# A change to a kernel

A Trainium2 kernel in Tile. Each change is traced through the code before it is run; then its result is given, and at the end why.

## The inputs

From the reference program:

~~~python
kernel_name = 'mk_macaron_d1_jaxref_r8_b676f5'
~~~

The reference program's inputs, by name, type and shape:

~~~text
L0_attn_x: float32 [8, 1024, 128]
L0_attn_W_q: float32 [512, 128]
L0_attn_W_k: float32 [512, 128]
L0_attn_W_v: float32 [128, 128]
L0_attn_W_alpha_w: float32 [512, 128]
L0_attn_W_alpha_b: float32 [512]
L0_attn_W_o: float32 [128, 128]
L0_ffn_q_node_w: float32 [15, 128]
L0_ffn_q_node_b: float32 [15]
L0_ffn_q_w1: float32 [16, 128, 64]
L0_ffn_q_b1: float32 [16, 64]
L0_ffn_q_w2: float32 [16, 64, 128]
L0_ffn_q_b2: float32 [16, 128]
L0_ffn_k_node_w: float32 [15, 128]
L0_ffn_k_node_b: float32 [15]
L0_ffn_k_w1: float32 [16, 128, 64]
L0_ffn_k_b1: float32 [16, 64]
L0_ffn_k_w2: float32 [16, 64, 128]
L0_ffn_k_b2: float32 [16, 128]
L0_ffn_v_node_w: float32 [15, 128]
L0_ffn_v_node_b: float32 [15]
L0_ffn_v_w1: float32 [16, 128, 64]
L0_ffn_v_b1: float32 [16, 64]
L0_ffn_v_w2: float32 [16, 64, 128]
L0_ffn_v_b2: float32 [16, 128]
~~~

## The kernel

This version passes the check below. Lines that stand in the diff are not repeated here, as marked.

~~~python
import math
from contextlib import ExitStack
import concourse.bass as bass
import concourse.tile as tile
from concourse import mybir
from concourse.bass import ds
from concourse._compat import with_exitstack
F32 = mybir.dt.float32
F32R = mybir.dt.float32r
F16 = mybir.dt.float16
BF16 = mybir.dt.bfloat16
I32 = mybir.dt.int32
AF = mybir.ActivationFunctionType
ALU = mybir.AluOpType
AX = mybir.AxisListType
PSUM = bass.MemoryType.PSUM
DRAM = bass.MemoryType.DRAM
PE = mybir.EngineType.PE
SP = mybir.EngineType.SP
P = 128
D = 128
S = 1024
TB = S // P
GB = 2
GT = GB * TB
NP = 3
NL = 16
HW = 64
NLP = NP * NL
NT = GT + NL - 1
NH = 8
DH = 64
EPS_LN = 1e-5
ONE_EPS = 1.0 + 1e-8
NEG = -3.0e38
# ... lines 36 to 43 stand in the diff
    nc = tc.nc
    x_in, out = a["x"], a["out"]
    NG = NB // GB
    NTOK = NB * TB
    def pool(name, bufs, **kw):
        return ctx.enter_context(tc.tile_pool(name=name, bufs=bufs, **kw))
    cp = pool("const", 1)
    drp = pool("dram", 1, space=DRAM)
# ... lines 52 to 68 stand in the diff
    nc.vector.memset(epsc, EPS_LN)
    nodew = cp.tile([P, NLP], F32, name="nodew")
    nodeb = cp.tile([NLP, 1], F32, name="nodeb")
    b1s = cp.tile([NLP, HW], F32, name="b1s")
    w2 = cp.tile([P, NLP * D], F32, name="w2")
    w1d = drp.tile([NLP * P, 2 * HW], F16, name="w1d")
    nc.sync.dma_start(nodew, a["nodew"])
    nc.sync.dma_start(nodeb, a["nodeb"])
    nc.sync.dma_start(b1s, a["b1"])
    nc.vector.memset(w2[HW:P, :], 0.0)
    nc.sync.dma_start(w2[: HW + 1, :], a["w2"])
    nc.vector.tensor_scalar_mul(nodew, nodew, 1.0 / XS)
    with tc.tile_pool(name="prep", bufs=1) as pp:
        w1 = pp.tile([P, NLP, HW], F32, name="w1")
        nc.sync.dma_start(w1, a["w1"].rearrange("l d h -> d l h"))
        amax = pp.tile([P, 1], F32, name="amax")
        nc.vector.tensor_reduce(amax, w1, AX.XY, ALU.max, apply_absolute_value=True)
        gmax = pp.tile([P, 1], F32, name="gmax")
        from concourse import bass_isa
        nc.gpsimd.partition_all_reduce(gmax, amax, P, bass_isa.ReduceOp.max)
        nc.vector.tensor_scalar_max(gmax, gmax, 2.0**-60)
        p2 = pp.tile([P, 1], F32, name="p2")
        nc.vector.tensor_scalar(p2.bitcast(I32), gmax.bitcast(I32), 0x7F800000, None, ALU.bitwise_and)
        sw = pp.tile([P, 1], F32, name="sw")
        nc.vector.reciprocal(sw, p2)
        nc.vector.tensor_scalar_mul(sw, sw, 2.0**14)
        w1s = pp.tile([P, NLP, HW], F32, name="w1s")
        nc.vector.tensor_scalar(w1s, w1, sw, None, ALU.mult)
        w1hl = pp.tile([P, NLP, 2, HW], F16, name="w1hl")
        nc.scalar.copy(w1hl[:, :, 0, :], w1s)
        nc.vector.tensor_tensor(w1hl[:, :, 1, :], w1s, w1hl[:, :, 0, :], ALU.subtract)
        nc.sync.dma_start(
            w1d.rearrange("(l p) f -> p l f", p=P), w1hl.rearrange("p l k h -> p l (k h)")
        )
        nc.vector.tensor_scalar(b1s, b1s, sw[:NLP], XS, ALU.mult, ALU.mult)
        isw = pp.tile([P, 1], F32, name="isw")
        nc.vector.tensor_scalar_mul(isw, p2, 2.0**-14 / XS)
        nc.vector.memset(isw[HW:P], 1.0)
        nc.vector.tensor_scalar(w2[:, : 2 * NL * D], w2[:, : 2 * NL * D], isw, None, ALU.mult)
        nc.vector.tensor_scalar(w2[:, 2 * NL * D :], w2[:, 2 * NL * D :], isw, 0.5, ALU.mult, ALU.mult)
# ... lines 109 to 117 stand in the diff
        nc.sync.dma_start(wf, a["wqka"].rearrange("k d h -> d k h"))
# ... lines 119 to 124 stand in the diff
        nc.sync.dma_start(bf[32:33, :], a["ba"])
        bh = pp.tile([P, NH * DH], F32R, name="bh")
        nc.vector.tensor_copy(bh, bf)
        nc.vector.tensor_copy(bal, bf)
        nc.vector.tensor_tensor(bal[32:64, :], bf[32:64, :], bh[32:64, :].bitcast(F32), ALU.subtract)
        of = pp.tile([P, P], F32, name="of")
        nc.vector.memset(of, 0.0)
        nc.vector.memset(of[0:1, :], 1.0)
        nc.vector.memset(of[32:33, :], 1.0)
        nc.vector.tensor_copy(onel, of)
    NSETS = 2
    xsd = [[drp.tile([NT * P, 2 * D], F16, name=f"xsd{s}{p}") for p in range(NP)] for s in range(NSETS)]
    ysd = [[drp.tile([NT * P, D], F32, name=f"ysd{s}{p}") for p in range(NP)] for s in range(NSETS)]
    zero = cp.tile([P, 2 * D], F16, name="zero")
    nc.vector.memset(zero, 0.0)
    for s in range(NSETS):
        for p in range(NP):
            nc.scalar.dma_start(
# ... lines 143 to 149 stand in the diff
        nc.vector.memset(h[HW : HW + 1, :], 1.0)
    hid_n = [0]
    sm = pool("small", 4)
    lnp = pool("ln", 2)
    rtp = pool("route", 2)
    ffp = pool("ff", 2)
    wp = pool("w1", 8)
    ynp = pool("yn", 1)
    atp = pool("att", 1)
    at2 = pool("att2", 2)
    sbp = pool("stb", 1)
# ... lines 161 to 168 stand in the diff
        for i in range(TB):
            nc.vector.bn_stats(st[:, i, :], x_sb[:, b * TB + i, :])
            nc.vector.bn_aggr(mv[:, i, :], st[:, i, :])
        ve = lnp.tile([P, TB], F32, name=f"ve{w}")
        nc.vector.tensor_scalar_add(ve, mv[:, :, 1], EPS_LN)
        r = lnp.tile([P, TB], F32, name=f"r{w}")
        nc.scalar.activation(r, ve, AF.Ln)
        nc.scalar.activation(r, r, AF.Exp, scale=-0.5)
        t = lnp.tile([P, TB], F32, name=f"t{w}")
        for _ in range(2):
            nc.vector.tensor_tensor(t, r, r, ALU.mult)
            nc.vector.tensor_tensor(t, t, ve, ALU.mult)
            nc.vector.tensor_scalar(t, t, -0.5, 1.5, ALU.mult, ALU.add)
            nc.vector.tensor_tensor(r, r, t, ALU.mult)
        return mv, r
    sorted_ = {}
    def ffn_sort(g, st_):
        oh = rtp.tile([P, GT, NLP], BF16, name="oh")
        xhs = []
        for bi in range(GB):
            b = g * GB + bi
# ... lines 190 to 196 stand in the diff
                xs = lnp.tile([P, 4, D], F32, name="xs")
                for i in range(4):
                    t = hf * 4 + i
                    nc.vector.tensor_scalar(
                        xs[:, i, :], x_sb[:, b * TB + t, :], mv[:, t, 0:1], rx[:, t : t + 1], ALU.subtract, ALU.mult
                    )
                xhh = xh[:, hf * 4 : hf * 4 + 4, :]
                nc.scalar.copy(xhh[:, :, :D], xs)
                nc.vector.tensor_tensor(xhh[:, :, D:], xs, xhh[:, :, :D], ALU.subtract)
                pt = psM.tile([P, 4, P], F32, name="pt", tag="m")
                for i in range(4):
                    nc.tensor.transpose(pt[:, i, :], xs[:, i, :], ident)
                xT = lnp.tile([P, 4 * P], F32, name="xT")
# ... lines 210 to 216 stand in the diff
                yield
            nc.vector.tensor_tensor(
                oh[:, bi * TB : (bi + 1) * TB, :],
                cnt,
                req[:, None, :].broadcast_to([P, TB, NLP]),
                ALU.is_equal,
            )
        s8 = [rtp.tile([P, NLP], BF16, name=f"s8_{bi}") for bi in range(GB)]
        with nc.allow_low_precision("counts up to 8"):
            for bi in range(GB):
                nc.vector.tensor_reduce(
                    s8[bi], oh[:, bi * TB : (bi + 1) * TB, :].rearrange("p t l -> p l t"), AX.X, ALU.add
                )
        tot = psM.tile([P, NLP], F32, name="tot", tag="m")
        for bi in range(GB):
            nc.tensor.matmul(tot, lhsT=ones, rhs=s8[bi], start=(bi == 0), stop=(bi == GB - 1))
        nt = rtp.tile([P, NLP], F32, name="nt")
        nc.vector.tensor_scalar(nt, tot, 1.0 / P, (P - 1) / (2.0 * P), ALU.mult, ALU.add)
        nc.vector.tensor_scalar(nt, nt, MAGIC, None, ALU.add)
        nc.vector.tensor_scalar(nt, nt, MAGIC, None, ALU.subtract)
        end = rtp.tile([P, NLP], F32, name="end")
        nc.vector.tensor_tensor_scan(end, rmask, nt, 0.0, ALU.mult, ALU.add)
        base = rtp.tile([P, NLP], F32, name="base")
        nc.vector.tensor_tensor(base, end, nt, ALU.subtract)
        nc.vector.tensor_scalar(base, base, float(P), -1.0, ALU.mult, ALU.add)
        pos = rtp.tile([P, GT, NP], I32, name="pos", bufs=4)
        for bi in range(GB):
            ohb = oh[:, bi * TB : (bi + 1) * TB, :]
            cum = psM.tile([P, TB, NLP], F32, name="cum", tag="m")
            nc.tensor.matmul(cum, lhsT=tri, rhs=ohb, start=True, stop=False)
            for bj in range(bi):
                nc.tensor.matmul(
                    cum, lhsT=ones, rhs=s8[bj][:, None, :].broadcast_to([P, TB, NLP]), start=False, stop=False
                )
            for i in range(TB - 1):
                n = TB - 1 - i
                nc.tensor.matmul(
                    cum[:, i + 1 :, :],
                    lhsT=ones,
                    rhs=ohb[:, i : i + 1, :].broadcast_to([P, n, NLP]),
                    start=False,
                    stop=(n == 1),
                )
            w = rtp.tile([P, TB, NLP], F32, name="slot_w", bufs=1)
            nc.vector.tensor_tensor(w, cum, base[:, None, :].broadcast_to([P, TB, NLP]), ALU.add)
            nc.vector.tensor_tensor(w, w, ohb, ALU.mult)
            pf = rtp.tile([P, TB, NP], F32, name="pf")
            nc.vector.tensor_reduce(pf, w.rearrange("p t (k l) -> p t k l", l=NL), AX.X, ALU.add)
            nc.vector.tensor_copy(pos[:, bi * TB : (bi + 1) * TB, :], pf)
            yield
        NR = NP * 32
        le = rtp.tile([NR, NL], F32, name="le")
        for p in range(NP):
            q = slice(32 * p, 32 * p + 32)
            nc.vector.tensor_scalar(
                le[q], end[q, p * NL : (p + 1) * NL], con[q, C_J : C_J + 1], None, ALU.is_le
            )
        leaf = rtp.tile([NR, 1], F32, name="leaf")
        nc.vector.tensor_reduce(leaf, le, AX.X, ALU.add)
        nc.vector.tensor_scalar(leaf, leaf, float(NL - 1), con[:NR, C_PB : C_PB + 1], ALU.min, ALU.add)
        toh = rtp.tile([NR, NLP], F32, name="toh")
        nc.vector.tensor_scalar(toh, iota48[:NR], leaf, None, ALU.is_equal)
        pr = psM.tile([P, 3 * NR], F32, name="pr", tag="m")
        nc.tensor.transpose(pr[:NLP, :NR], toh, ident[:NR, :NR])
        tohT = rtp.tile([NLP, NR], F32, name="tohT")
        nc.vector.tensor_copy(tohT, pr[:NLP, :NR])
        nc.tensor.matmul(pr[:HW, NR : 2 * NR], lhsT=b1s, rhs=tohT, start=True, stop=True)
        b1c = rtp.tile([HW, NR], F32, name="b1c")
        nc.vector.tensor_copy(b1c, pr[:HW, NR : 2 * NR])
        nc.tensor.matmul(pr[:1, 2 * NR : 3 * NR], lhsT=leaf, rhs=ident[:NR, :NR], start=True, stop=True)
        lrow = rtp.tile([1, NR], I32, name="lrow")
        nc.vector.tensor_scalar_mul(lrow, pr[:1, 2 * NR : 3 * NR], float(P))
        sorted_[g] = (pos, b1c, lrow)
        yield
        for p in range(NP):
            for i in range(GT):
                nc.gpsimd.indirect_dma_start(
                    out=xsd[st_][p],
                    out_offset=bass.IndirectOffsetOnAxis(ap=pos[:, i, p : p + 1], axis=0),
                    in_=xhs[i // TB][:, i % TB, :],
                    in_offset=None,
                )
            yield
# ... lines 300 to 353 stand in the diff
            nc.gpsimd.indirect_dma_start(
                out=yn[:, i, :],
                out_offset=None,
                in_=ysd[st_][p],
                in_offset=bass.IndirectOffsetOnAxis(ap=pos[:, bi * TB + i, p : p + 1], axis=0),
            )
        return yn
    def attention(b, store):
        g, bi = divmod(b, GB)
        pos = sorted_[g][0]
        yq, yk, yv = [ffn_gather(p, bi, g % NSETS, pos) for p in range(NP)]
        yield
        qk = []
        for nm, y, sc in (("q", yq, 1.0 / math.sqrt(D)), ("k", yk, None)):
            th = atp.tile([P, S], F32R, name=f"{nm}h")
            tl = atp.tile([P, S], F32R, name=f"{nm}l")
            for hf in range(2):
                pt = psT.tile([P, 4, P], F32, name="ptq", tag="pt")
                for i in range(4):
                    nc.tensor.transpose(pt[:, i, :], y[:, hf * 4 + i, :], ident)
                s = slice(hf * 512, hf * 512 + 512)
                ptf = pt.rearrange("p t d -> p (t d)")
                if sc is None:
                    nc.scalar.copy(th[:, s], ptf)
                    nc.vector.tensor_tensor(tl[:, s], ptf, th[:, s].bitcast(F32), ALU.subtract)
                else:
                    nc.scalar.mul(th[:, s], ptf, sc)
                    nc.vector.scalar_tensor_tensor(
                        tl[:, s], ptf, sc, th[:, s].bitcast(F32), ALU.mult, ALU.subtract
                    )
# ... lines 384 to 396 stand in the diff
            rs = sm.tile([P, 1], F32, name="rs")
# ... lines 398 to 416 stand in the diff
            nc.vector.scalar_tensor_tensor(xt, o, ri, xt, ALU.mult, ALU.add)
            yield
        if store:
            nc.sync.dma_start(
                out[b].rearrange("(t p) d -> p t d", p=P), x_sb[:, b * TB : (b + 1) * TB, :]
            )
# ... lines 423 to 592 stand in the diff
    c[:, C_ID : C_ID + P] = np.eye(P)
    c[:, C_TRI : C_TRI + P] = np.triu(np.ones((P, P)))
    for l in range(NL):
        n = 0
        need = 0
        for depth in range(4):
            bit = (l >> (3 - depth)) & 1
            for p in range(NP):
                c[p * NL + n, C_PATH + p * NL + l] = 1.0 if bit else -1.0
            need += bit
            n = 2 * n + 1 + bit
        for p in range(NP):
            c[:, C_REQ + p * NL + l] = need
    c[:, C_RM : C_RM + NLP] = 1.0
    c[:, C_RM : C_RM + NLP : NL] = 0.0
    c[:, C_LI : C_LI + NL] = np.arange(NL)
    c[:, C_J] = np.arange(P) % 32
    c[:, C_PB] = np.minimum(np.arange(P) // 32, NP - 1) * NL
    return c
def _lay_out(i):
    import numpy as np
    f = {k: np.asarray(v) for k, v in i.items()}
    pre = ["L0_ffn_q_", "L0_ffn_k_", "L0_ffn_v_"]
    def cat(name):
        return np.concatenate([f[p + name] for p in pre], 0)
    nw = np.zeros((NP, NL, D), np.float32)
    nb = np.zeros((NP, NL, 1), np.float32)
    for k, p in enumerate(pre):
        nw[k, : NL - 1] = f[p + "node_w"]
        nb[k, : NL - 1, 0] = f[p + "node_b"]
    w2b = np.concatenate([cat("w2"), cat("b2")[:, None, :]], 1)
    arrays = {
        "x": f["L0_attn_x"],
        "con": _constants(),
        "nodew": nw.reshape(NLP, D).T,
        "nodeb": nb.reshape(NLP, 1),
        "w1": cat("w1"),
        "b1": cat("b1"),
        "w2": w2b.transpose(1, 0, 2).reshape(HW + 1, NLP * D),
        "wqka": np.stack([f["L0_attn_W_q"].T, f["L0_attn_W_k"].T, f["L0_attn_W_alpha_w"].T]),
        "ba": f["L0_attn_W_alpha_b"].reshape(1, NH * DH),
        "wv": f["L0_attn_W_v"].T,
        "wo": f["L0_attn_W_o"].T,
    }
    return {k: np.ascontiguousarray(v) for k, v in arrays.items()}
def kernel(**inputs):
    import concourse.bacc as bacc
    from concourse.bass_utils import run_bass_kernel_spmd
    nc = bacc.Bacc("TRN2", target_bir_lowering=False, num_devices=1)
    arrays = _lay_out(inputs)
    aps = {
        k: nc.dram_tensor(f"in_{k}", v.shape, mybir.dt.from_np(v.dtype), kind="ExternalInput").ap()
        for k, v in arrays.items()
    }
    shape = arrays["x"].shape
    aps["out"] = nc.dram_tensor("out_x", shape, F32, kind="ExternalOutput").ap()
    with tile.TileContext(nc) as tc:
        macaron(tc, aps, NB=shape[0])
    r = run_bass_kernel_spmd(nc, [{f"in_{k}": v for k, v in arrays.items()}], core_ids=[0])
    return r.results[0]["out_x"]
~~~

## The check

Each version is built for the chip and then run in the instruction-level simulator with its race detector on. The run must end, and the outputs must be finite and agree with the reference within bounds. A version can fail by a data race, a semaphore race, a deadlock, NaN or inf, wrong values, a read of memory that it has not written, or a refusal by the build. The simulator fills memory that was never written with NaN and refuses most reads of bytes that still belong to an earlier tile. Tile gives a tile its slot at its first write; tiles of one tag take their slots in the order in which the code first writes them, while other ready work may be reordered; a deadlock over slots is found when the kernel is built.

## Change 1, to the kernel above

~~~diff
--- before.py
+++ after.py
@@ -36,8 +36,8 @@
 MAGIC = 12582912.0
 XS = 1024.0
 WHY = "leaf numbers are clamped to 0..15 when they are computed"
-C_ID, C_TRI, C_PATH, C_REQ, C_RM, C_LI, C_J, C_PB = 0, 128, 256, 304, 352, 400, 416, 417
-NCONST = 418
+C_ID, C_REQ, C_RM, C_LI, C_J, C_PB, C_TRI, C_PATH = 0, 128, 176, 224, 240, 241, 242, 370
+NCON, NCONST = 242, 418
 TRACE = []
 @with_exitstack
 def macaron(ctx: ExitStack, tc: tile.TileContext, a: dict, NB: int = 8):
@@ -52,17 +52,20 @@
     nc.scalar.preload_act_table_set("natural_log_exp_and_others")
     x_sb = cp.tile([P, NTOK, D], F32, name="x_sb")
     xv = x_in.rearrange("b (t p) d -> p (b t) d", p=P)
-    con = cp.tile([P, NCONST], F32, name="con")
-    nc.sync.dma_start(con, a["con"])
+    con = cp.tile([P, NCON], F32, name="con")
+    nc.sync.dma_start(con, a["con"][:, :NCON])
     for b in range(NB):
         nc.scalar.dma_start(x_sb[:, b * TB : (b + 1) * TB, :], xv[:, b * TB : (b + 1) * TB, :])
     ident = con[:, C_ID : C_ID + P]
     tri = cp.tile([P, P], BF16, name="tri")
-    nc.vector.tensor_copy(tri, con[:, C_TRI : C_TRI + P])
+    path = cp.tile([NLP, NLP], BF16, name="path")
+    with tc.tile_pool(name="prep0", bufs=1) as pp:
+        tmp = pp.tile([P, NCONST - NCON], F32, name="tmp")
+        nc.sync.dma_start(tmp, a["con"][:, NCON:])
+        nc.vector.tensor_copy(tri, tmp[:, C_TRI - NCON : C_TRI - NCON + P])
+        nc.vector.tensor_copy(path, tmp[:NLP, C_PATH - NCON : C_PATH - NCON + NLP])
     ones = cp.tile([P, P], BF16, name="ones")
     nc.vector.memset(ones, 1.0)
-    path = cp.tile([NLP, NLP], BF16, name="path")
-    nc.vector.tensor_copy(path, con[:NLP, C_PATH : C_PATH + NLP])
     req = con[:, C_REQ : C_REQ + NLP]
     rmask = con[:, C_RM : C_RM + NLP]
     epsc = cp.tile([P, 1], F32, name="epsc")
@@ -109,9 +112,8 @@
     wqka = cp.tile([P, 3, 2, NH * DH], F32R, name="wqka")
     bal = cp.tile([P, NH * DH], F32R, name="bal")
     onel = cp.tile([P, P], F32R, name="onel")
-    wv = cp.tile([P, D], F32, name="wv")
+    wv = cp.tile([P, 2, D], F32R, name="wv")
     wo = cp.tile([P, D], F32, name="wo")
-    nc.sync.dma_start(wv, a["wv"])
     nc.sync.dma_start(wo, a["wo"])
     with tc.tile_pool(name="prep2", bufs=1) as pp:
         wf = pp.tile([P, 3, NH * DH], F32, name="wf")
@@ -119,6 +121,10 @@
         for k in range(3):
             nc.scalar.copy(wqka[:, k, 0, :], wf[:, k, :])
             nc.vector.tensor_tensor(wqka[:, k, 1, :], wf[:, k, :], wqka[:, k, 0, :].bitcast(F32), ALU.subtract)
+        wvf = pp.tile([P, D], F32, name="wvf")
+        nc.sync.dma_start(wvf, a["wv"])
+        nc.scalar.copy(wv[:, 0, :], wvf)
+        nc.vector.tensor_tensor(wv[:, 1, :], wvf, wv[:, 0, :].bitcast(F32), ALU.subtract)
         bf = pp.tile([P, NH * DH], F32, name="bf")
         nc.vector.memset(bf, 0.0)
         nc.sync.dma_start(bf[0:1, :], a["ba"])
@@ -143,7 +149,7 @@
                 xsd[s][p].rearrange("(t p) f -> p t f", p=P),
                 zero[:, None, :].broadcast_to([P, NT, 2 * D]),
             )
-    NHID = 6
+    NHID = 4
     hid = [cp.tile([P, P], F32, name=f"hid{i}") for i in range(NHID)]
     for h in hid:
         nc.vector.memset(h, 0.0)
@@ -161,8 +167,7 @@
     sb2 = pool("stb2", 2)
     psS = pool("psS", 1, space=PSUM)
     psT = pool("psT", 2, space=PSUM)
-    psO = pool("psO", 1, space=PSUM)
-    psM = pool("psM", 3, space=PSUM)
+    psM = pool("psM", 4, space=PSUM)
     def ln_stats(b, w):
         st = lnp.tile([P, TB, 6], F32, name=f"st{w}")
         mv = lnp.tile([P, TB, 2], F32, name=f"mv{w}")
@@ -190,7 +195,7 @@
             mv, r = ln_stats(b, "s")
             rx = lnp.tile([P, TB], F32, name="rx")
             nc.vector.tensor_scalar_mul(rx, r, XS)
-            xh = rtp.tile([P, TB, 2 * D], F16, name="xh", bufs=3)
+            xh = rtp.tile([P, TB, 2 * D], F16, name="xh")
             xhs.append(xh)
             cnt = psM.tile([P, TB, NLP], F32, name="cnt", tag="m")
             for hf in range(2):
@@ -210,7 +215,7 @@
                 nc.scalar.copy(xT, pt)
                 sc = psM.tile([NLP, 4 * P], F32, name="sc", tag="m")
                 nc.tensor.matmul(sc, lhsT=nodew, rhs=xT, start=True, stop=True)
-                bits = lnp.tile([NLP, 4, P], BF16, name="bits")
+                bits = lnp.tile([NLP, 4, P], BF16, name="bits", bufs=1)
                 nc.vector.tensor_scalar(bits, sc, nodeb, 0.0, ALU.add, ALU.is_ge)
                 for i in range(4):
                     nc.tensor.matmul(cnt[:, hf * 4 + i, :], lhsT=bits[:, i, :], rhs=path, start=True, stop=True)
@@ -300,54 +305,64 @@
     iota48 = cp.tile([P, NLP], F32, name="iota48")
     for p in range(NP):
         nc.vector.tensor_scalar_add(iota48[:, p * NL : (p + 1) * NL], con[:, C_LI : C_LI + NL], float(p * NL))
-    def ffn_tiles(g, p, st_):
+    def ffn_tiles(g, st_):
         pos, b1c, lrow = sorted_[g]
         XC = 8
-        for c0 in range(0, NT, XC):
+        def load(p, c0):
             nx = min(XC, NT - c0)
             xt = ffp.tile([P, 2, XC * P], F16, name="xt")
             for k in range(2):
                 nc.sync.dma_start_transpose(
                     xt[:, k, : nx * P], xsd[st_][p][c0 * P : (c0 + nx) * P, k * D : (k + 1) * D]
                 )
-            for q0 in range(0, nx, 4):
-                nq = min(4, nx - q0)
-                j0 = c0 + q0
-                col = 32 * p + j0
-                _, vs = nc.values_load_multi_w_load_instructions(
-                    lrow[0:1, col : col + nq],
-                    engines=[SP],
-                    min_val=0,
-                    max_val=(NLP - 1) * P,
-                    skip_runtime_bounds_check_because=WHY,
-                )
-                _, vp = nc.values_load_multi_w_load_instructions(
-                    lrow[0:1, col : col + nq],
-                    engines=[PE],
-                    min_val=0,
-                    max_val=(NLP - 1) * P,
-                    skip_runtime_bounds_check_because=WHY,
-                )
-                p1 = psM.tile([HW, 4, P], F32, name="p1", tag="m")
-                for j in range(nq):
-                    w = wp.tile([P, 2 * HW], F16, name="w")
-                    nc.sync.dma_start(w, w1d[ds(vs[j], P), :])
-                    s = slice((q0 + j) * P, (q0 + j + 1) * P)
-                    nc.tensor.matmul(p1[:, j, :], lhsT=w[:, :HW], rhs=xt[:, 0, s], start=True, stop=False)
-                    nc.tensor.matmul(p1[:, j, :], lhsT=w[:, :HW], rhs=xt[:, 1, s], start=False, stop=False)
-                    nc.tensor.matmul(p1[:, j, :], lhsT=w[:, HW:], rhs=xt[:, 0, s], start=False, stop=True)
-                p2 = psM.tile([P, 4, D], F32, name="p2", tag="m")
-                for j in range(nq):
-                    h = hid[hid_n[0] % NHID]
-                    hid_n[0] += 1
-                    nc.scalar.activation(h[:HW, :], p1[:, j, :], AF.Relu, bias=b1c[:, col + j : col + j + 1])
-                    nc.tensor.matmul(p2[:, j, :], lhsT=h, rhs=w2[:, ds(vp[j], D)], start=True, stop=True)
-                y = ffp.tile([P, 4, D], F32, name="y")
-                nc.vector.tensor_copy(y[:, :nq, :], p2[:, :nq, :])
-                nc.scalar.dma_start(
-                    ysd[st_][p][j0 * P : (j0 + nq) * P, :].rearrange("(t p) f -> p t f", p=P), y[:, :nq, :]
-                )
-                yield
+            return xt
+        def leaves(p, j0, nq, engine):
+            col = 32 * p + j0
+            return nc.values_load_multi_w_load_instructions(
+                lrow[0:1, col : col + nq],
+                engines=[engine],
+                min_val=0,
+                max_val=(NLP - 1) * P,
+                skip_runtime_bounds_check_because=WHY,
+            )[1]
+        def layer1(p, j0, nq, xt, q0):
+            vs = leaves(p, j0, nq, SP)
+            p1 = psM.tile([HW, 4, P], F32, name="p1", tag="m")
+            for j in range(nq):
+                w = wp.tile([P, 2 * HW], F16, name="w")
+                nc.sync.dma_start(w, w1d[ds(vs[j], P), :])
+                s = slice((q0 + j) * P, (q0 + j + 1) * P)
+                nc.tensor.matmul(p1[:, j, :], lhsT=w[:, :HW], rhs=xt[:, 0, s], start=True, stop=False)
+                nc.tensor.matmul(p1[:, j, :], lhsT=w[:, :HW], rhs=xt[:, 1, s], start=False, stop=False)
+                nc.tensor.matmul(p1[:, j, :], lhsT=w[:, HW:], rhs=xt[:, 0, s], start=False, stop=True)
+            return p1
+        def layer2(p, j0, nq, p1):
+            vp = leaves(p, j0, nq, PE)
+            p2 = psM.tile([P, 4, D], F32, name="p2", tag="m")
+            for j in range(nq):
+                h = hid[hid_n[0] % NHID]
+                hid_n[0] += 1
+                col = 32 * p + j0 + j
+                nc.scalar.activation(h[:HW, :], p1[:, j, :], AF.Relu, bias=b1c[:, col : col + 1])
+                nc.tensor.matmul(p2[:, j, :], lhsT=h, rhs=w2[:, ds(vp[j], D)], start=True, stop=True)
+            y = ffp.tile([P, 4, D], F32, name="y")
+            nc.scalar.copy(y[:, :nq, :], p2[:, :nq, :])
+            nc.scalar.dma_start(
+                ysd[st_][p][j0 * P : (j0 + nq) * P, :].rearrange("(t p) f -> p t f", p=P), y[:, :nq, :]
+            )
+        before = None
+        for p in range(NP):
+            for c0 in range(0, NT, XC):
+                xt = load(p, c0)
+                for q0 in range(0, min(XC, NT - c0), 4):
+                    j0 = c0 + q0
+                    nq = min(4, NT - j0)
+                    p1 = layer1(p, j0, nq, xt, q0)
+                    if before:
+                        layer2(*before)
+                    before = (p, j0, nq, p1)
+                    yield
+        layer2(*before)
     def ffn_gather(p, bi, st_, pos):
         yn = ynp.tile([P, TB, D], F32, name=f"yn{p}", bufs=2 if p == 2 else 1)
         for i in range(TB):
@@ -384,13 +399,16 @@
             qk.append((th, tl))
         yield
         (qh, ql), (kh, kl) = qk
-        for i in range(TB):
+        def scores(i):
             qs = slice(i * P, (i + 1) * P)
             sc = psS.tile([P, S], F32, name="sc_s")
             for hf in range(2):
                 ks = slice(hf * 512, hf * 512 + 512)
                 for n, (l, r) in enumerate(((qh, kh), (qh, kl), (ql, kh))):
                     nc.tensor.matmul(sc[:, ks], lhsT=l[:, qs], rhs=r[:, ks], start=(n == 0), stop=(n == 2))
+            return sc
+        sc = scores(0)
+        for i in range(TB):
             mx = sm.tile([P, 1], F32, name="mx")
             nc.vector.tensor_reduce(mx, sc, AX.X, ALU.max, negate=True)
             pe = at2.tile([P, S], F32, name="pe")
@@ -398,19 +416,18 @@
             nc.scalar.activation(pe, sc, AF.Exp, bias=mx, accum_out=rs)
             ri = sm.tile([P, 1], F32, name="ri")
             nc.vector.reciprocal(ri, rs)
+            if i + 1 < TB:
+                sc = scores(i + 1)
             pTs = []
             for hf in range(2):
-                pT = at2.tile([P, 4, P], F32, name="pT", bufs=3)
+                pT = at2.tile([P, 4, P], F32, name="pT")
                 pTs.append(pT)
                 pt = psT.tile([P, 4, P], F32, name="ptp", tag="pt")
                 for j in range(4):
                     c = hf * 4 + j
                     nc.tensor.transpose(pt[:, j, :], pe[:, c * P : (c + 1) * P], ident)
-                if hf == 0:
-                    nc.scalar.copy(pT, pt)
-                else:
-                    nc.vector.tensor_copy(pT, pt)
-            o = psO.tile([P, D], F32, name="o")
+                nc.scalar.copy(pT, pt)
+            o = psT.tile([P, D], F32, name="o", tag="pt")
             for c in range(TB):
                 nc.tensor.matmul(o, lhsT=pTs[c // 4][:, c % 4, :], rhs=yv[:, c, :], start=(c == 0), stop=(c == TB - 1))
             xt = x_sb[:, b * TB + i, :]
@@ -423,170 +440,177 @@
     gd = drp.tile([NB * NH, S], F32, name="gd")
     HS = S // 2
     NR = GB * NH
-    def mixer(g):
-        stats = [ln_stats(g * GB + bi, "m") for bi in range(GB)]
-        vl = [sb2.tile([P, 1], F32, name=f"vl{bi}") for bi in range(GB)]
-        dl = [sb2.tile([P, NH], F32, name=f"dl{bi}") for bi in range(GB)]
-        for hf in range(2):
-            hs = slice(hf * HS, (hf + 1) * HS)
-            ab = sb2.tile([P, 4, 64], F32, name="ab")
-            nc.gpsimd.memset(ab, 0.0)
-            vps = [sbp.tile([P, HS], F32, name=f"vp{bi}") for bi in range(GB)]
-            ws = [sbp.tile([P, HS], F32, name=f"w{bi}") for bi in range(GB)]
-            for bi in range(GB):
-                b = g * GB + bi
-                vp, w = vps[bi], ws[bi]
-                mv, r = stats[bi]
-                t0 = hf * 4
-                xs = lnp.tile([P, 4, D], F32, name="xs")
-                for i in range(4):
-                    nc.vector.tensor_scalar(
-                        xs[:, i, :],
-                        x_sb[:, b * TB + t0 + i, :],
-                        mv[:, t0 + i, 0:1],
-                        r[:, t0 + i : t0 + i + 1],
-                        ALU.subtract,
-                        ALU.mult,
-                    )
-                pt = psM.tile([P, 4, P], F32, name="pt", tag="m")
-                for i in range(4):
-                    nc.tensor.transpose(pt[:, i, :], xs[:, i, :], ident)
-                xT = lnp.tile([P, 4 * P], F32, name="xT")
-                nc.scalar.copy(xT, pt)
-                hh = sbp.tile([P, 4 * P], F32R, name="hh")
-                nc.vector.tensor_copy(hh, xT)
-                hl = sbp.tile([P, 4 * P], F32R, name="hl")
-                nc.vector.tensor_tensor(hl, xT, hh.bitcast(F32), ALU.subtract)
-                pv = psM.tile([P, 4 * P], F32, name="pv", tag="m")
-                nc.tensor.matmul(pv, lhsT=wv, rhs=xT, start=True, stop=True)
-                sg = sb2.tile([P, 4 * P], F32, name="sg", tag="e")
-                nc.vector.tensor_scalar(sg, pv, 0.0, 2e-8, ALU.is_ge, ALU.mult)
-                nc.vector.scalar_tensor_tensor(vp, sg, -1e-8, pv, ALU.add, ALU.add)
-                nc.vector.tensor_tensor(w[:, 1:], vp[:, : HS - 1], vp[:, 1:], ALU.subtract)
+    half = {}
+    def mixer_front(g, hf):
+        if hf == 0:
+            half[g] = dict(stats=[ln_stats(g * GB + bi, "m") for bi in range(GB)])
+            half[g]["vl"] = sb2.tile([P, GB], F32, name="vl")
+        stats, vl = half[g]["stats"], half[g]["vl"]
+        ab = sb2.tile([P, 4, 64], F32, name="ab")
+        nc.gpsimd.memset(ab, 0.0)
+        vps = [sb2.tile([P, HS], F32, name=f"vp{bi}") for bi in range(GB)]
+        ws = [sb2.tile([P, HS], F32, name=f"w{bi}") for bi in range(GB)]
+        half[g, hf] = ab, vps, ws
+        for bi in range(GB):
+            b = g * GB + bi
+            vp, w = vps[bi], ws[bi]
+            mv, r = stats[bi]
+            t0 = hf * 4
+            xs = lnp.tile([P, 4, D], F32, name="xs")
+            for i in range(4):
+                nc.vector.tensor_scalar(
+                    xs[:, i, :],
+                    x_sb[:, b * TB + t0 + i, :],
+                    mv[:, t0 + i, 0:1],
+                    r[:, t0 + i : t0 + i + 1],
+                    ALU.subtract,
+                    ALU.mult,
+                )
+            pt = psM.tile([P, 4, P], F32, name="pt", tag="m")
+            for i in range(4):
+                nc.tensor.transpose(pt[:, i, :], xs[:, i, :], ident)
+            ptf = pt.rearrange("p t d -> p (t d)")
+            hh = sbp.tile([P, 4 * P], F32R, name="hh")
+            nc.scalar.copy(hh, ptf)
+            hl = sbp.tile([P, 4 * P], F32R, name="hl")
+            nc.vector.tensor_tensor(hl, ptf, hh.bitcast(F32), ALU.subtract)
+            pv = psM.tile([P, 4 * P], F32, name="pv", tag="m")
+            nc.tensor.matmul(pv, lhsT=wv[:, 0, :], rhs=hh, start=True, stop=False)
+            nc.tensor.matmul(pv, lhsT=wv[:, 0, :], rhs=hl, start=False, stop=False)
+            nc.tensor.matmul(pv, lhsT=wv[:, 1, :], rhs=hh, start=False, stop=True)
+            nc.vector.tensor_scalar(vp, pv, 0.0, 2e-8, ALU.is_ge, ALU.mult)
+            nc.vector.scalar_tensor_tensor(vp, vp, -1e-8, pv, ALU.add, ALU.add)
+            nc.vector.tensor_tensor(w[:, 1:], vp[:, : HS - 1], vp[:, 1:], ALU.subtract)
+            if hf == 0:
+                nc.vector.memset(w[:, 0:1], 0.0)
+                nc.vector.tensor_copy(vl[:, bi : bi + 1], vp[:, HS - 1 :])
+            else:
+                nc.vector.tensor_tensor(w[:, 0:1], vl[:, bi : bi + 1], vp[:, 0:1], ALU.subtract)
+            for i in range(4):
+                ts_ = slice(i * P, (i + 1) * P)
+                pss = []
+                for k in range(3):
+                    pk = psM.tile([P, NH * DH], F32, name=f"pk{k}", tag="m")
+                    nc.tensor.matmul(pk, lhsT=hh[:, ts_], rhs=wqka[:, k, 0, :], start=True, stop=False)
+                    nc.tensor.matmul(pk, lhsT=hh[:, ts_], rhs=wqka[:, k, 1, :], start=False, stop=False)
+                    nc.tensor.matmul(pk, lhsT=hl[:, ts_], rhs=wqka[:, k, 0, :], start=False, stop=(k < 2))
+                    if k == 2:
+                        nc.tensor.matmul(pk, lhsT=onel, rhs=bal, start=False, stop=True)
+                    pss.append(pk)
+                kk = sb2.tile([P, NH * DH], F32, name="kk")
+                nc.scalar.copy(kk, pss[1])
+                nc.vector.tensor_tensor(kk, pss[0], kk, ALU.mult)
+                nc.vector.tensor_reduce(
+                    ab[:, i, 32 + bi * NH : 32 + (bi + 1) * NH],
+                    kk.rearrange("p (h d) -> p h d", d=DH),
+                    AX.X,
+                    ALU.add,
+                )
+                e = sb2.tile([P, NH * DH], F32, name="e")
+                rl = sb2.tile([P, NH * DH], F32, name="rl", tag="kk")
+                nc.scalar.activation(e, pss[2], AF.Abs)
+                nc.scalar.activation(rl, pss[2], AF.Relu)
+                nc.scalar.activation(e, e, AF.Exp, scale=-1.0)
+                nc.scalar.activation(e, e, AF.Ln, bias=1.0)
+                nc.vector.tensor_tensor(e, rl, e, ALU.add)
+                nc.vector.tensor_reduce(
+                    ab[:, i, bi * NH : (bi + 1) * NH],
+                    e.rearrange("p (h d) -> p h d", d=DH),
+                    AX.X,
+                    ALU.add,
+                )
+                yield
+    def mixer_back(g, hf):
+        ab, vps, ws = half[g, hf]
+        hs = slice(hf * HS, (hf + 1) * HS)
+        pt = psM.tile([64, 4, P], F32, name="pab", tag="m")
+        for i in range(4):
+            nc.tensor.transpose(pt[:, i, :], ab[:, i, :], ident)
+        ar = sbp.tile([NR, HS], F32, name="ar")
+        br = sbp.tile([NR, HS], F32, name="br")
+        nc.scalar.mul(ar, pt[:NR].rearrange("p t d -> p (t d)"), -1.0)
+        nc.scalar.mul(br, pt[32 : 32 + NR].rearrange("p t d -> p (t d)"), DH**-0.5)
+        if hf == 0:
+            m = sbp.tile([NR, HS + 1], F32, name="m")
+            R = sbp.tile([NR, HS + 1], F32, name="R")
+            half[g]["mR"] = m, R
+            half[g]["dl"] = sb2.tile([P, GB * NH], F32, name="dl")
+            nc.vector.memset(m[:, 0:1], NEG)
+            nc.vector.memset(R[:, 0:1], 0.0)
+        else:
+            m, R = half[g]["mR"]
+            nc.vector.tensor_copy(m[:, 0:1], m[:, HS:])
+            nc.vector.tensor_copy(R[:, 0:1], R[:, HS:])
+        dl = half[g]["dl"]
+        nc.vector.tensor_tensor_scan(m[:, 1:], ar, br, m[:, 0:1], ALU.add, ALU.max)
+        nc.vector.tensor_tensor(ar, ar, m[:, :HS], ALU.add)
+        nc.vector.tensor_tensor(ar, ar, m[:, 1:], ALU.subtract)
+        nc.vector.tensor_tensor(br, br, m[:, 1:], ALU.subtract)
+        nc.scalar.activation(ar, ar, AF.Exp)
+        nc.scalar.activation(br, br, AF.Exp)
+        nc.vector.tensor_tensor_scan(R[:, 1:], ar, br, R[:, 0:1], ALU.mult, ALU.add)
+        nc.vector.reciprocal(br, R[:, 1:])
+        nc.vector.scalar_tensor_tensor(ar, ar, ONE_EPS, R[:, :HS], ALU.mult, ALU.mult)
+        nc.vector.tensor_tensor(ar, ar, br, ALU.mult)
+        nc.sync.dma_start(gd[g * NR : (g + 1) * NR, hs], ar)
+        yield
+        for bi in range(GB):
+            b = g * GB + bi
+            acc = vps[bi]
+            for h in range(NH):
+                r = g * NR + bi * NH + h
+                gb = sb2.tile([P, HS], F32, name="gb", bufs=3)
+                nc.sync.dma_start(gb, gd[r : r + 1, hs].broadcast_to([P, HS]))
+                last = dl[:, bi * NH + h : bi * NH + h + 1]
+                nc.vector.tensor_tensor_scan(gb, ws[bi], gb, 0.0 if hf == 0 else last, ALU.add, ALU.mult)
                 if hf == 0:
-                    nc.vector.memset(w[:, 0:1], 0.0)
-                    nc.vector.tensor_copy(vl[bi], vp[:, HS - 1 :])
+                    nc.scalar.copy(last, gb[:, HS - 1 :])
+                if h == 0:
+                    nc.vector.scalar_tensor_tensor(acc, acc, float(NH), gb, ALU.mult, ALU.add)
                 else:
-                    nc.vector.tensor_tensor(w[:, 0:1], vl[bi], vp[:, 0:1], ALU.subtract)
-                for i in range(4):
-                    ts_ = slice(i * P, (i + 1) * P)
-                    pss = []
-                    for k in range(3):
-                        pk = psM.tile([P, NH * DH], F32, name=f"pk{k}", tag="m")
-                        nc.tensor.matmul(pk, lhsT=hh[:, ts_], rhs=wqka[:, k, 0, :], start=True, stop=False)
-                        nc.tensor.matmul(pk, lhsT=hh[:, ts_], rhs=wqka[:, k, 1, :], start=False, stop=False)
-                        nc.tensor.matmul(pk, lhsT=hl[:, ts_], rhs=wqka[:, k, 0, :], start=False, stop=(k < 2))
-                        if k == 2:
-                            nc.tensor.matmul(pk, lhsT=onel, rhs=bal, start=False, stop=True)
-                        pss.append(pk)
-                    kk = sb2.tile([P, NH * DH], F32, name="kk")
-                    nc.scalar.copy(kk, pss[1])
-                    nc.vector.tensor_tensor(kk, pss[0], kk, ALU.mult)
-                    nc.vector.tensor_reduce(
-                        ab[:, i, 32 + bi * NH : 32 + (bi + 1) * NH],
-                        kk.rearrange("p (h d) -> p h d", d=DH),
-                        AX.X,
-                        ALU.add,
-                    )
-                    e = sb2.tile([P, NH * DH], F32, name="e")
-                    nc.scalar.activation(e, pss[2], AF.Abs)
-                    nc.scalar.activation(e, e, AF.Exp, scale=-1.0)
-                    nc.scalar.activation(e, e, AF.Ln, bias=1.0)
-                    nc.vector.scalar_tensor_tensor(e, pss[2], 0.0, e, ALU.max, ALU.add)
-                    nc.vector.tensor_reduce(
-                        ab[:, i, bi * NH : (bi + 1) * NH],
-                        e.rearrange("p (h d) -> p h d", d=DH),
-                        AX.X,
-                        ALU.add,
-                    )
+                    nc.vector.tensor_tensor(acc, acc, gb, ALU.add)
+                if h % 2:
                     yield
-            pt = psM.tile([64, 4, P], F32, name="pab", tag="m")
+            po = psM.tile([P, 4, D], F32, name="po", tag="m")
             for i in range(4):
-                nc.tensor.transpose(pt[:, i, :], ab[:, i, :], ident)
-            ar = sbp.tile([NR, HS], F32, name="ar")
-            br = sbp.tile([NR, HS], F32, name="br")
-            nc.scalar.mul(ar, pt[:NR].rearrange("p t d -> p (t d)"), -1.0)
-            nc.scalar.mul(br, pt[32 : 32 + NR].rearrange("p t d -> p (t d)"), DH**-0.5)
-            if hf == 0:
-                m = sbp.tile([NR, HS + 1], F32, name="m")
-                R = sbp.tile([NR, HS + 1], F32, name="R")
-                nc.vector.memset(m[:, 0:1], NEG)
-                nc.vector.memset(R[:, 0:1], 0.0)
-            else:
-                nc.vector.tensor_copy(m[:, 0:1], m[:, HS:])
-                nc.vector.tensor_copy(R[:, 0:1], R[:, HS:])
-            nc.vector.tensor_tensor_scan(m[:, 1:], ar, br, m[:, 0:1], ALU.add, ALU.max)
-            nc.vector.tensor_tensor(ar, ar, m[:, :HS], ALU.add)
-            nc.vector.tensor_tensor(ar, ar, m[:, 1:], ALU.subtract)
-            nc.vector.tensor_tensor(br, br, m[:, 1:], ALU.subtract)
-            nc.scalar.activation(ar, ar, AF.Exp)
-            nc.scalar.activation(br, br, AF.Exp)
-            nc.vector.tensor_tensor_scan(R[:, 1:], ar, br, R[:, 0:1], ALU.mult, ALU.add)
-            nc.vector.reciprocal(br, R[:, 1:])
-            nc.vector.scalar_tensor_tensor(ar, ar, ONE_EPS, R[:, :HS], ALU.mult, ALU.mult)
-            nc.vector.tensor_tensor(ar, ar, br, ALU.mult)
-            nc.sync.dma_start(gd[g * NR : (g + 1) * NR, hs], ar)
-            for bi in range(GB):
-                b = g * GB + bi
-                acc = vps[bi]
-                for h in range(NH):
-                    r = g * NR + bi * NH + h
-                    gb = sb2.tile([P, HS], F32, name="gb", bufs=3)
-                    nc.sync.dma_start(gb, gd[r : r + 1, hs].broadcast_to([P, HS]))
-                    ini = 0.0 if hf == 0 else dl[bi][:, h : h + 1]
-                    nc.vector.tensor_tensor_scan(gb, ws[bi], gb, ini, ALU.add, ALU.mult)
-                    if hf == 0:
-                        nc.scalar.copy(dl[bi][:, h : h + 1], gb[:, HS - 1 :])
-                    if h == 0:
-                        nc.vector.scalar_tensor_tensor(acc, acc, float(NH), gb, ALU.mult, ALU.add)
-                    else:
-                        nc.vector.tensor_tensor(acc, acc, gb, ALU.add)
-                    if h % 4 == 3:
-                        yield
-                po = psM.tile([P, 4, D], F32, name="po", tag="m")
-                for i in range(4):
-                    nc.tensor.matmul(po[:, i, :], lhsT=acc[:, i * P : (i + 1) * P], rhs=wo, start=True, stop=True)
-                xt = x_sb[:, b * TB + hf * 4 : b * TB + hf * 4 + 4, :]
-                nc.vector.tensor_tensor(xt, po, xt, ALU.add)
+                nc.tensor.matmul(po[:, i, :], lhsT=acc[:, i * P : (i + 1) * P], rhs=wo, start=True, stop=True)
+            xt = x_sb[:, b * TB + hf * 4 : b * TB + hf * 4 + 4, :]
+            nc.vector.tensor_tensor(xt, po, xt, ALU.add)
     def chain(*gens):
         for g in gens:
             yield from g
-    def tiles(g):
-        for p in range(NP):
-            yield from ffn_tiles(g, p, g % NSETS)
     def att(g, last):
         for bi in range(GB):
             yield from attention(g * GB + bi, last)
+    def mark(name):
+        TRACE.append((len(nc.cur_bb.bb.instructions), name))
     def together(parts):
         todo = []
-        for n, (count, gen, _) in enumerate(parts):
-            todo += [((k + 0.5) / count, n) for k in range(count)]
+        for n, (name, a0, a1, count, gen) in enumerate(parts):
+            todo += [(a0 + (a1 - a0) * (k + 0.5) / count, n) for k in range(count)]
         for _, n in sorted(todo):
-            mark(parts[n][2])
-            next(parts[n][1], None)
-        for _, gen, name in parts:
-            mark(name)
-            for _ in gen:
+            mark(parts[n][0])
+            next(parts[n][4], None)
+        for part in sorted(parts, key=lambda q: q[2]):
+            mark(part[0])
+            for _ in part[4]:
                 pass
-    def mark(name):
-        TRACE.append((len(nc.cur_bb.bb.instructions), name))
-    def phase(kind, g, last):
-        name = kind + str(g) + ("'" if last else "")
-        if kind == "S":
-            return 10, ffn_sort(g, g % NSETS), name
-        if kind == "F":
-            return 24, tiles(g), name
-        if kind == "T":
-            return 20, att(g, last), name
-        return 24, mixer(g), name
-    slots = {}
+    plan = []
     for g in range(NG):
-        for k, at in (("S", 0), ("F", 1), ("T", 2), ("B", 3)):
-            slots.setdefault(g + at, []).append(phase(k, g, False))
-        for k, at in (("S", 4), ("F", 5), ("T", 6)):
-            slots.setdefault(g + at, []).append(phase(k, g, True))
-    for t in sorted(slots):
-        together(slots[t][::-1])
+        st = g % NSETS
+        plan += [
+            (f"S{g}", g, g + 1, 10, ffn_sort(g, st)),
+            (f"F{g}", g + 1, g + 2, 24, ffn_tiles(g, st)),
+            (f"T{g}", g + 2, g + 3, 20, att(g, False)),
+            (f"X{g}", g + 3, g + 3.5, 8, mixer_front(g, 0)),
+            (f"X{g}", g + 3.5, g + 4, 8, mixer_front(g, 1)),
+            (f"Y{g}", g + 3.5, g + 4, 10, mixer_back(g, 0)),
+            (f"Y{g}", g + 4, g + 4.5, 10, mixer_back(g, 1)),
+            (f"S{g}'", g + 4.5, g + 5.2, 10, ffn_sort(g, st)),
+            (f"F{g}'", g + 5.2, g + 6.2, 24, ffn_tiles(g, st)),
+            (f"T{g}'", g + 6.2, g + 7.2, 20, att(g, True)),
+        ]
+    together(plan)
 def _constants():
     import numpy as np
     c = np.zeros((P, NCONST), np.float32)
~~~

### Trace

1. The diff in order.
   - Constant columns are renumbered. `NCON` = 242 columns stay in `con`, and the other 176 go through `prep0`'s `tmp` into `tri` and `path`.
   - `wv` becomes [P, 2, D] F32R, filled from `wvf`.
   - `NHID` goes from 6 to 4. `psO` goes, and `psM` goes from 3 to 4.
   - `xh` drops from 3 to 2 buffers and `bits` from 2 to 1.
   - `ffn_tiles` now covers all three `p` in one generator, with `layer2` one step behind `layer1`.
   - Attention computes `scores(i + 1)` early. `pT` has 2 buffers, and `o` uses tag `pt`.
   - The mixer is split into front and back, with `vp` and `w` in `sb2`.
   - `together` is called once on one global `plan` instead of once per slot.

2. Constants. The ranges are ID 0..127, REQ 128..175, RM 176..223, LI 224..239, J 240, PB 241, TRI 242..369 and PATH 370..417, which fill 418 exactly. `_constants` writes by the same names. `tmp` holds columns 242..417, so TRI is read at 0..127 and PATH at 128..175. All 242 columns of `con` are loaded before `ident`, `req` and `rmask` read them. No wrong index here.

3. Is `wv` legal and written? `nc.scalar.copy(wv[:, 0, :], wvf)` and the following subtract write both halves. `hh` and `hl` are F32R as well. The three matmuls into `pv` carry start on the first and stop on the last. Each vector instruction has one PSUM tensor input: `ptf` with `hh`, and `pv` with `vp`. `tensor_tensor(kk, pss[0], kk)` also has only one. The operands stand.

4. PSUM. Before: `psS` 2 banks, `psT` 2, `psO` 1, `psM` 3, in all 8. After: 2 + 2 + 4 = 8. That matches the eight banks of 2 KiB per partition that the Trainium skill's PSUM page gives.

5. SBUF, as a difference. `vp0`, `vp1`, `w0`, `w1` gain one buffer of 2048 bytes each, +8192. `wv` adds 512. `hid` loses 1024, `xh` 4096, `pT` 2048, `bits` 1024, `con` 704. The net is -192 bytes, before removed `hh`-side and `dl` trifles, so there is no meaningful growth.

6. Attention. Can `sc = scores(i + 1)` overwrite scores still needed? `psS` has one buffer, and the readers of the old `sc`, the reduce and `activation(pe, sc, AF.Exp...)`, are written before the new call. The new tile waits on readers that themselves need nothing from it. For i = 7 no call is made. `o` under tag `pt` follows two `ptp` tiles, whose readers are the two `scalar.copy` lines, already in the code. These close.

7. The global plan depends on each count covering the work of its generator, because `together` calls `next` exactly `count` times at the planned positions. What remains runs only in the last loop, `for part in sorted(parts, key=lambda q: q[2])`, after every planned step of every group. Counts against yields:
   - `ffn_sort`: 2 × 2 half yields, 2 for `pos`, 1 after `sorted_`, 3 scatters = 10. Nothing follows the tenth. Count 10 suffices.
   - `attention`: 1 after the gathers, 1 after `qk`, 8 rows = 10, twice = 20. Behind the last stands only the output store when `store` is set, and leaving it to the end is harmless because `x_sb` is then final.
   - `mixer_front`: 2 × 4 = 8, nothing behind. Count 8 suffices.
   - `mixer_back`: 1 + 2 × 4 = 9 yields, and `po` for bi = 1 follows the ninth. Count 10 runs it.

8. `ffn_tiles`: NT = 16 + 15 = 31. c0 = 0, 8, 16, 24 with nx = 8, 8, 8, 7, each split at q0 = 0 and 4. That is 8 yields per `p`, 24 in all.
   - Trip 1: `layer1(0, 0, 4)`, `before` is None, yield.
   - Trip 2: `layer1` for j0 = 4, then `layer2` for j0 = 0, yield.
   - Trip 13: `layer1` for p = 1, j0 = 16, then `layer2` for j0 = 12.
   - Trip 24: `layer1(2, 28, 3)`, then `layer2` for j0 = 24, `before = (2, 28, 3, p1)`, yield.

   The closing `layer2(*before)` needs a 25th `next`. The plan gives `(f"F{g}", g + 1, g + 2, 24, ...)`.

9. Does another line issue that 25th call before T0? F0's planned positions end below 2, and no other entry holds this generator. The only remaining caller is the final drain. So F0's `layer2` for p = 2, tiles 28..30, is issued after T3' at 10.2. The old code drained each slot, so there the leftover would have run before the next phase. Now T0, at 2..3, gathers from `ysd[0][2]` with those rows not yet written in code order.

10. Which failure comes first? The late call reads F0's `b1c` in `activation(h[:HW, :], p1[:, j, :], AF.Relu, bias=b1c[...])`, and F0's `p1`. A tile is released only after all its accessors.
    - `b1c` is in `rtp` with 2 buffers. S0's and S1's tiles take both slots. F0's last reader and F1's last reader are in the drain. S2 must first write a third `b1c`, so it waits for F0's drained activation.
    - `p1` is in `psM`, tag `m`, 4 slots. F0, F1, F2 and F3 would each leave one held, which is a second blockage by itself.

11. Could the scheduler move that drained activation forward, since other ready work may be reordered? It writes `h = hid[hid_n[0] % NHID]`. `hid_n` rises in code order, so the drained call takes its buffers after all eight F phases. Each F plans 93 - 3 = 90 tiles, and 8 × 90 = 720, so the drain starts at hid[0]. Its previous user is number 716, in F3'. The write must follow the matmul that reads number 716's contents.
    - That matmul is in F3', which needs S3' to have finished, and before it S2.
    - S2 waits for `b1c` release by the drained activation.

    The chain is closed: drained F0 activation → F3' matmul → later `b1c` and `p1` tiles → release by the drained F0 activation. No buffer count printed opens it.

12. Remaining set order. S0' at 4.5 rewrites `xsd[0]` after F2's `layer1` at 4. F0' at 5.2 rewrites `ysd[0]` after T2 at 5. F2' at 7.2 follows T0' at 7.2. Apart from the leftover, the two sets suffice. `pos`, with 4 buffers, is reused by S0' after T0.

13. Weighing. The premature gathers of `ysd` could give a bad read or wrong values where `pos` points into tiles 28..30, but that needs a run. The slot cycle exists on every schedule and is found while the kernel is built, so it comes first. Forecast: deadlock over slots, from the one missing step of `ffn_tiles`.

Verdict before the run: it deadlocks (chance of passing: 4 in 100).

### Result

The version deadlocked.

~~~text
DeadlockException: Deadlock detected!
Tile ab_7885 (needed by I-7886, InstMemset from kernel.py::450) is waiting for a slot of tag 'ab' (without tag= or offset=, a tile's tag is its name) of pool 'stb2' (bufs=2); all of that tag's slots are held by ab_4773, ab_6275.
Tile m_9177 (needed by I-9180, InstMemset from kernel.py::538) is waiting for a slot of tag 'm' (without tag= or offset=, a tile's tag is its name) of pool 'stb' (bufs=1); all of that tag's slots are held by m_6184.
Tile R_9178 (needed by I-9181, InstMemset from kernel.py::539) is waiting for a slot of tag 'R' (without tag= or offset=, a tile's tag is its name) of pool 'stb' (bufs=1); all of that tag's slots are held by R_6185.
Tile b1c_3783 (needed by I-3784, InstTensorCopy from kernel.py::290) is waiting for a slot of tag 'b1c' (without tag= or offset=, a tile's tag is its name) of pool 'route' (bufs=2); all of that tag's slots are held by b1c_1636, b1c_461.
Tile xs_5144 (needed by I-5145, InstTensorScalarPtr from kernel.py::205) is waiting for a slot of tag 'xs' (without tag= or offset=, a tile's tag is its name) of pool 'ln' (bufs=2); all of that tag's slots are held by xs_4779, xs_4864.
Tile xt_5229 (needed by I-5230, InstDmaTransposeAnt from kernel.py::315) is waiting for a slot of tag 'xt' (without tag= or offset=, a tile's tag is its name) of pool 'ff' (bufs=2); all of that tag's slots are held by xt_4600, xt_4994.
Tile mvm_7821 (needed by I-7823, InstBNStatsAggregate from kernel.py::176) is waiting for a slot of tag 'mvm' (without tag= or offset=, a tile's tag is its name) of pool 'ln' (bufs=2); all of that tag's slots are held by mvm_4709, mvm_4741.
If the tiles on a line above must be live at the same time, raise bufs= for their tag or give some of them another tag.
  line 673, in kernel: with tile.TileContext(nc) as tc:
~~~

## Trying a fix

Steps 8 to 11 found it. `b1c_3783` is the third `b1c` of `route`, held out by `b1c_461` and `b1c_1636`, whose last readers are the drained `layer2` calls; the other lines likely follow. Both F entries need 25 planned steps, so that the closing `layer2(*before)` precedes attention.

~~~diff
--- before.py
+++ after.py
@@ -601,5 +601,5 @@
         plan += [
             (f"S{g}", g, g + 1, 10, ffn_sort(g, st)),
-            (f"F{g}", g + 1, g + 2, 24, ffn_tiles(g, st)),
+            (f"F{g}", g + 1, g + 2, 25, ffn_tiles(g, st)),
             (f"T{g}", g + 2, g + 3, 20, att(g, False)),
             (f"X{g}", g + 3, g + 3.5, 8, mixer_front(g, 0)),
@@ -608,5 +608,5 @@
             (f"Y{g}", g + 4, g + 4.5, 10, mixer_back(g, 1)),
             (f"S{g}'", g + 4.5, g + 5.2, 10, ffn_sort(g, st)),
-            (f"F{g}'", g + 5.2, g + 6.2, 24, ffn_tiles(g, st)),
+            (f"F{g}'", g + 5.2, g + 6.2, 25, ffn_tiles(g, st)),
             (f"T{g}'", g + 6.2, g + 7.2, 20, att(g, True)),
         ]
~~~

F0's 25th step falls at 1.98, before T0 at 2.025; F0' ends at 6.18, before T0' at 6.225. No `p1` or `b1c` then stays held to the drain. The tightest count is tag `m`: sort's `cnt`, two `p1` and one `p2` fill exactly 4 slots. Mixer `ab`, `vp`, `w` and `m` are released before their reuse. The remaining risk is a race or a value fault that the deadlock hid. Chance of passing: 88 in 100.

The patched version passed the check.

The run confirms that a 25th planned step per F entry lets the build finish and the outputs agree; the patched version was not run on a chip. It cures the fault for the check and gives up none of the change. The F' entry was not tested alone. Draining a generator after its last planned step would also mend it. "The tightest count" is false: `cnt`, one `p1` and `pk0` to `pk2` make five tiles for 4 slots, eased because `pk1`'s copy frees its slot before `pk2` is written.

## Why change 1 failed

The deciding rule is Tile's: a slot is freed only after all accessors of its tile, wherever the code issues them. Before the change two things protected these lines. Each `p2` was computed in the same step as its `p1`, with nothing behind the last yield, and `together` ran once per slot and drained every generator before the next slot began. The change took away both.

On a chip. The build stops while the instructions are being ordered, so no program exists and nothing reaches a chip.

The trace in hindsight. Steps 7 to 11 decided it: 24 yields against a needed 25th step, the drain at the end, and the `hid` order that keeps the drained call late. The message settles the `b1c` blockage, and the second run settles that the missing step brought it about.

The sum of step 5 holds: its items give 8192 + 512 - 1024 - 4096 - 2048 - 1024 - 704 = -192. Its closing aside is wrong: `hh` and `hl` keep their size and pool, and `dl` holds as many bytes in one tile of 16 columns as before in two of 8. Nothing in the verdict rests on that.

Step 12 holds as well: F2's plan entry spans 3 to 4, so its `layer1` calls are all issued before S0' begins at 4.5, in the patched version too.

To carry over. When a software-pipelined generator gains work after its last yield, and a scheduler calls it a fixed number of times, check that count against yields plus one and find where the leftover is issued.
